# Cross-attention scores, softmax residual and a top-2 mixture-of-experts FFN in one hand-synchronised kernel

A Trainium2 kernel in raw Bass, reviewed for correctness before it was run.

## The reference

~~~python
import numpy as np
import jax
import jax.numpy as jnp
def _softmax(x, axis=-1):
    return jax.nn.softmax(x, axis=axis)
def _gelu(x):
    return jax.nn.gelu(x, approximate=True)
def _silu(x):
    return jax.nn.silu(x)
def _sigmoid(x):
    return jax.nn.sigmoid(x)
def _layernorm(x, axis=-1, eps=1e-05):
    m = jnp.mean(x, axis=axis, keepdims=True)
    v = jnp.var(x, axis=axis, keepdims=True)
    return (x - m) / jnp.sqrt(v + eps)
def _scatter_add(tgt, idx, src, axis=0):
    return tgt.at[idx].add(src)
def _segment_sum(src, seg, n):
    return jax.ops.segment_sum(src, seg, n)
kernel_name = 'mk_xattn_ffn_d1_seqx_r4_ddef49'
def setup_inputs(seed: int=0):
    np.random.seed(seed)
    _w = jnp.asarray
    def _rec_inputs():
        import jax
        import jax.numpy as jnp
        _rk = jax.random.key(seed)
        x = 0.5 + 0.2887 * jax.random.normal(jax.random.fold_in(_rk, 1), (4, 512, 512), jnp.float32)
        _lenS = 512 - jax.random.randint(jax.random.fold_in(_rk, 7), (4,), 0, max(1, 512 // 4) + 1, jnp.int32)
        _lenS2 = 512 - jax.random.randint(jax.random.fold_in(_rk, 8), (4,), 0, max(1, 512 // 4) + 1, jnp.int32)
        _ctx_512P = jax.random.normal(jax.random.fold_in(_rk, 11), (4, 16, 128), jnp.float32)
        _ctx_512c = jax.random.dirichlet(jax.random.fold_in(_rk, 511), 0.3 * jnp.ones((16,), jnp.float32), (4, 512))
        _ctx_512t = jnp.einsum('bsk,bkd->bsd', _ctx_512c, _ctx_512P)
        _ctx_512t = _ctx_512t * jax.lax.rsqrt(jnp.mean(jnp.square(_ctx_512t)) + 1e-12) * 0.953939
        ctx_512 = 7.22013e-05 + 1.00017 * (_ctx_512t + 0.3 * jax.random.normal(jax.random.fold_in(_rk, 611), (4, 512, 128), jnp.float32))
        _validS = jnp.arange(512)[None, :] < _lenS[:, None]
        _validS2 = jnp.arange(512)[None, :] < _lenS2[:, None]
        _causal = jnp.tril(jnp.ones((512, 512), dtype=bool))
        mask_SxS2_bk1 = jnp.broadcast_to(_validS2[0:1, :], (512, 512))
        mask_BxS2_bf0 = jnp.logical_not(jnp.ones((4, 512), dtype=bool))
        return (x, ctx_512, mask_SxS2_bk1, mask_BxS2_bf0)
    x, ctx_512, mask_SxS2_bk1, mask_BxS2_bf0 = _rec_inputs()
    def _L0_xattn_setup():
        import jax, jax.numpy as jnp
        import numpy as np
        B, S, H = (8, 512, 128)
        key = jax.random.key(seed)
        kq, kk, kqc, kwq, kwk = jax.random.split(key, 5)
        q = jax.random.normal(kq, (B, S, H), dtype=jnp.float32)
        k = jax.random.normal(kk, (B, S, H), dtype=jnp.float32)
        qc_score = jax.random.uniform(kqc, (B, S, S), dtype=jnp.float32)
        attn_mask = jnp.triu(jnp.ones((S, S), dtype=bool), k=1)
        key_padding_mask = jnp.zeros((B, S), dtype=bool)
        scale = 1.0 / np.sqrt(H)
        Wq = jax.random.normal(kwq, (H, H), dtype=jnp.float32) * scale
        Wk = jax.random.normal(kwk, (H, H), dtype=jnp.float32) * scale
        bq = jnp.zeros((H,), dtype=jnp.float32)
        bk = jnp.zeros((H,), dtype=jnp.float32)
        return {'q': q, 'k': k, 'attn_mask': attn_mask, 'key_padding_mask': key_padding_mask, 'qc_score': qc_score, 'Wq': Wq, 'bq': bq, 'Wk': Wk, 'bk': bk}
    _L0_xattn_all = _L0_xattn_setup()
    _L0_xattn_in = {k: v for k, v in _L0_xattn_all.items() if k in ('Wq', 'bq', 'Wk', 'bk')}
    del _L0_xattn_all
    def _L0_ffn_setup():
        import jax, jax.numpy as jnp
        import numpy as np
        B, S, D, I, E, K = (4, 256, 512, 256, 8, 2)
        key = jax.random.key(seed)
        ks = jax.random.split(key, 7)
        def w(k, shape, fan_in):
            return jax.random.normal(k, shape, dtype=jnp.float32) * fan_in ** (-0.5)
        return {'hidden_states': jax.random.normal(ks[0], (B, S, D), dtype=jnp.float32), 'router_w': w(ks[1], (D, E), D), 'gate_up_w': w(ks[2], (E, D, 2 * I), D), 'down_w': w(ks[3], (E, I, D), I), 'shared_gate_w': w(ks[4], (D, I), D), 'shared_up_w': w(ks[5], (D, I), D), 'shared_down_w': w(ks[6], (I, D), I)}
    _L0_ffn_all = _L0_ffn_setup()
    _L0_ffn_in = {k: v for k, v in _L0_ffn_all.items() if k in ('router_w', 'gate_up_w', 'down_w', 'shared_gate_w', 'shared_up_w', 'shared_down_w')}
    del _L0_ffn_all
    return {'x': x, 'ctx_512': ctx_512, 'mask_SxS2_bk1': mask_SxS2_bk1, 'mask_BxS2_bf0': mask_BxS2_bf0, 'L0_xattn_Wq': _L0_xattn_in['Wq'], 'L0_xattn_bq': _L0_xattn_in['bq'], 'L0_xattn_Wk': _L0_xattn_in['Wk'], 'L0_xattn_bk': _L0_xattn_in['bk'], 'L0_ffn_router_w': _L0_ffn_in['router_w'], 'L0_ffn_gate_up_w': _L0_ffn_in['gate_up_w'], 'L0_ffn_down_w': _L0_ffn_in['down_w'], 'L0_ffn_shared_gate_w': _L0_ffn_in['shared_gate_w'], 'L0_ffn_shared_up_w': _L0_ffn_in['shared_up_w'], 'L0_ffn_shared_down_w': _L0_ffn_in['shared_down_w']}
def reference(x, ctx_512, mask_SxS2_bk1, mask_BxS2_bf0, L0_xattn_Wq, L0_xattn_bq, L0_xattn_Wk, L0_xattn_bk, L0_ffn_router_w, L0_ffn_gate_up_w, L0_ffn_down_w, L0_ffn_shared_gate_w, L0_ffn_shared_up_w, L0_ffn_shared_down_w):
    import jax
    import jax.numpy as jnp
    def _L0_xattn_ref(q, k, attn_mask, key_padding_mask, qc_score, Wq, bq, Wk, bk):
        import jax, jax.numpy as jnp
        import numpy as np
        B, S, H = (8, 512, 128)
        qp = jnp.einsum('bsh,oh->bso', q, Wq) + bq
        kp = jnp.einsum('bth,oh->bto', k, Wk) + bk
        scaling = jnp.asarray(float(H) ** (-0.5), dtype=qp.dtype)
        scores = jnp.einsum('bsh,bth->bst', qp, kp) * scaling
        scores = scores * qc_score
        mask = attn_mask[None, :, :] | key_padding_mask[:, None, :]
        scores = jnp.where(mask, -jnp.inf, scores)
        return jax.nn.softmax(scores, axis=-1)
    def _L0_ffn_ref(hidden_states, router_w, gate_up_w, down_w, shared_gate_w, shared_up_w, shared_down_w):
        import jax, jax.numpy as jnp
        import numpy as np
        B, S, D, I, E, K = (4, 256, 512, 256, 8, 2)
        Bb, Ss, Dd = hidden_states.shape
        x = hidden_states.reshape(-1, Dd)
        T = x.shape[0]
        shared = jax.nn.silu(x @ shared_gate_w) * (x @ shared_up_w) @ shared_down_w
        logits = x @ router_w
        top_val, top_idx = jax.lax.top_k(logits, K)
        probs = jnp.zeros_like(logits).at[jnp.arange(T)[:, None], top_idx].set(jax.nn.sigmoid(top_val))
        xin = probs.T[:, :, None] * x[None]
        gu = jnp.einsum('etd,edf->etf', xin, gate_up_w)
        gate, up = jnp.split(gu, 2, axis=-1)
        h = jax.nn.silu(gate) * up
        expert_out = jnp.einsum('eti,eid->etd', h, down_w)
        combined = shared + expert_out.sum(axis=0)
        return combined.reshape(Bb, Ss, Dd)
    x = x + _L0_xattn_ref(ctx_512, ctx_512, mask_SxS2_bk1, mask_BxS2_bf0, _layernorm(x, axis=-1), L0_xattn_Wq, L0_xattn_bq, L0_xattn_Wk, L0_xattn_bk)
    x = x + _L0_ffn_ref(_layernorm(x, axis=-1), L0_ffn_router_w, L0_ffn_gate_up_w, L0_ffn_down_w, L0_ffn_shared_gate_w, L0_ffn_shared_up_w, L0_ffn_shared_down_w)
    return x
_drawn_inputs = setup_inputs
def setup_inputs(seed=0):
    import zlib
    import numpy as np
    out = dict(_drawn_inputs(seed))
    spreads = {'L0_xattn_bq': (0.0, 0.1), 'L0_xattn_bk': (0.0, 0.1)}
    factors = {}
    for name, (base, spread) in spreads.items():
        noise = np.random.default_rng([zlib.crc32(name.encode()), seed]).standard_normal(out[name].shape)
        drawn = base * np.exp(spread * noise) if base else spread * noise
        out[name] = jnp.asarray(drawn.astype(out[name].dtype))
    for name, factor in factors.items():
        out[name] = (out[name] * factor).astype(out[name].dtype)
    return out
~~~

## The kernel

A first version; none has passed the check yet.

The kernel computes the masked, layernorm-weighted attention and its residual for 16 row tiles in a software pipeline over all engines, and writes the normalised rows to DRAM. It then builds the expert routing on chip: one-hot top-2 choices, prefix ranks by matmul, and a table of 39 padded jobs of 128 rows. The FFN runs as 55 uniform jobs, 16 for the shared expert and 39 gathered by index, whose outputs are added into DRAM by accumulating scatters. Dead attention buffers are reused so that all nine fp32 expert weight sets stay in SBUF.

~~~python
import numpy as np
import concourse.bass as bass
from concourse import mybir
from contextlib import ExitStack
P = 128
B, S, D, H = 4, 512, 512, 128
T = B * S
TILES = T // P
RT = S // P
KC = D // P
E, K, I = 8, 2, 256
IC = I // P
SHARED = E
ROUTED = (K * T + E * (P - 1)) // P
JOBS = TILES + ROUTED
EPS = 1e-5
SCALING = float(H) ** -0.5
BIG = 3e38
LAG = 2
HEAD = RT + LAG
LOOP_END = B - 1
SLOTS = 4
def build(nc, x, ctx, mask, kpad, wq, bq, wk, bk, router_w, gate_up_w, down_w, sg_w, su_w, sd_w, out):
    f32, bf16, i32, u8 = mybir.dt.float32, mybir.dt.bfloat16, mybir.dt.int32, mybir.dt.uint8
    ALU, ACT, X = mybir.AluOpType, mybir.ActivationFunctionType, mybir.AxisListType.X
    x_t = x.rearrange("b (r p) d -> (b r) p d", p=P)
    out_t = out.rearrange("(t p) d -> t p d", p=P)
    xn_dram = nc.dram_tensor("xn_rows", (T, D), f32, kind="Internal").ap()
    xn_t = xn_dram.rearrange("(t p) d -> t p d", p=P)
    stack = ExitStack()
    with stack:
        def sb(name, shape, dt=f32):
            return stack.enter_context(nc.sbuf_tensor(name, shape, dt))
        def sem(name):
            return stack.enter_context(nc.semaphore(name))
        def sems(name, n=SLOTS):
            return [sem(f"{name}{i}") for i in range(n)]
        gu = sb("gu", [P, E + 1, KC, 2 * I])
        dn = sb("dn", [P, E + 1, IC, D])
        rw = sb("rw", [P, KC, E])
        wqk = sb("wqk", [P, 2, H])
        wqkT = sb("wqkT", [P, 2, H])
        bqk = sb("bqk", [P, 2])
        ident = sb("ident", [P, P])
        ones = sb("ones", [P, P])
        triangle = sb("triangle", [P, P])
        ctx_all = sb("ctx_all", [P, TILES * H + 2 * S])
        ctx_in = ctx_all[:, 0:TILES * H].rearrange("p (t h) -> p t h", h=H)
        ctxT = ctx_all[:, TILES * H:].rearrange("p (a s) -> p a s", a=2)
        qkT = sb("qkT", [P, 2 * T])
        qT = qkT[:, 0:T]
        kT = qkT[:, T:2 * T]
        q_tile = sb("q_tile", [P, SLOTS, P])
        mask_in = sb("mask_in", [P, RT, S], u8)
        kpad_in = sb("kpad_in", [P, B, S], u8)
        pens = sb("pens", [P, RT + B + SLOTS, S], bf16)
        mask_pen = pens[:, 0:RT]
        kpad_pen = pens[:, RT:RT + B]
        pen = pens[:, RT + B:]
        xin = sb("xin", [P, SLOTS, D])
        sc = sb("sc", [P, SLOTS, S])
        x2 = sb("x2", [P, SLOTS, D])
        xn = sb("xn", [P, SLOTS, D])
        bn1 = sb("bn1", [P, SLOTS, 6])
        mv1 = sb("mv1", [P, SLOTS, 2])
        bn2 = sb("bn2", [P, SLOTS, 6])
        mv2 = sb("mv2", [P, SLOTS, 2])
        ve1 = sb("ve1", [P, SLOTS])
        ve2 = sb("ve2", [P, SLOTS])
        rstd1 = sb("rstd1", [P, SLOTS])
        rstd2 = sb("rstd2", [P, SLOTS])
        rowmax = sb("rowmax", [P, SLOTS])
        nbias = sb("nbias", [P, SLOTS])
        rowsum = sb("rowsum", [P, SLOTS])
        rinv = sb("rinv", [P, SLOTS])
        mhalf = sb("mhalf", [P, 1])
        xg = sc
        xT = sb("xT", [P, 2, KC, P])
        sg = sb("sg", [P, 2, I])
        h = sb("h", [P, 2, I])
        hT = sb("hT", [P, 2, IC, P])
        y = xin
        jprob = sb("jprob", [P, JOBS])
        jexpert = sb("jexpert", [P, JOBS], i32)
        jgather = sb("jgather", [P, ROUTED], i32)
        jscatter = sb("jscatter", [P, ROUTED], i32)
        gidx = sb("gidx", [P, SLOTS, 1], i32)
        sidx = sb("sidx", [P, SLOTS, 1], i32)
        NG = ROUTED + 1
        spare = [0]
        def old(name_, shape):
            n = int(np.prod(shape[1:]))
            at, spare[0] = spare[0], spare[0] + n
            letters = "abc"[:len(shape) - 1]
            return pens[:].rearrange("p r s -> p (r s)").bitcast(f32)[:, at:at + n].rearrange(
                f"p ({' '.join(letters)}) -> p {' '.join(letters)}", **dict(zip(letters[1:], shape[2:])))
        G = old("G", [P, K * TILES, NG])
        lg = sb("lg", [P, TILES, E])
        eq = old("eq", [P, TILES, E])
        key = old("key", [P, TILES, E])
        lg2 = old("lg2", [P, TILES, E])
        oh = sb("oh", [P, K, TILES, E])
        ohs = sb("ohs", [P, TILES, E])
        top = sb("top", [P, K, TILES])
        best = sb("best", [P, TILES])
        prob = sb("prob", [P, K, TILES])
        pexp = sb("pexp", [P, K, TILES])
        idx8 = old("idx8", [P, TILES, E])
        rank = old("rank", [P, 2, TILES, E])
        cum = old("cum", [P, 2, TILES, E])
        cnt = sb("cnt", [P, E])
        k128 = old("k128", [P, E, TILES])
        cmp = old("cmp", [P, E, TILES])
        ntile = sb("ntile", [P, 4, E])
        place = old("place", [P, TILES, E])
        slot1 = sb("slot1", [P, K, TILES])
        base = sb("base", [P, E])
        a128 = sb("a128", [P, NG])
        R = ctx_all[:, 0:K * TILES * 2 * ROUTED].rearrange("p (c m a) -> p c m a", m=2, a=ROUTED)
        acol = sb("acol", [P, K * TILES])
        bcol = sb("bcol", [P, K * TILES])
        tok1 = sb("tok1", [P, K, TILES])
        iota1 = sb("iota1", [P, P])
        OB = qkT[:].rearrange("p (c j) -> p c j", j=P)
        ecmp = sb("ecmp", [P, ROUTED, E])
        efl = sb("efl", [P, ROUTED])
        amap = sb("amap", [P, 2, ROUTED])
        pidx = sb("pidx", [P, 1])
        hole = sb("hole", [P, ROUTED])
        jf = sb("jf", [P, ROUTED])
        bank = [stack.enter_context(nc.psum_tensor(f"bank{i}", [P, 512], f32)) for i in range(8)]
        ps_score = bank[0:2]
        ps_xnT = bank[2:4]
        ps_logit = bank[4]
        ps_ctxT = bank[7]
        ps_proj = bank[5:7]
        ps_g = bank[0:2]
        ps_xT = bank[2]
        ps_hT = bank[3]
        ps_y = bank[5:7]
        ps_rank = bank[4]
        ps_map = bank[7]
        ld_ctx, ld_small, ld_mask, ld_rw, ld_ws, ld_w = sem("ld_ctx"), sem("ld_small"), sem("ld_mask"), sem("ld_rw"), sem("ld_ws"), sem("ld_w")
        ld_x, st_x2, st_xn = sems("ld_x"), sems("st_x2"), sems("st_xn")
        ld_xg, ld_x2, st_y = sems("ld_xg"), sems("ld_x2"), sems("st_y")
        gt_xg, add_y = sems("gt_xg"), sems("add_y")
        st_trash = sem("st_trash")
        c_pool = sem("c_pool")
        c_zero = sem("c_zero")
        pen_ready0 = sem("pen_ready0")
        wT_ps, wT_ready, ctxT_ps, ctxT_ready, proj_ps, proj_ready = (
            sem("wT_ps"), sem("wT_ready"), sem("ctxT_ps"), sem("ctxT_ready"), sem("proj_ps"), sem("proj_ready"))
        bq_ready = sem("bq_ready")
        q_ready, score_ps, xstat, bn1_s, bn2_s, ve1_s, ve2_s = (
            sem("q_ready"), sem("score_ps"), sem("xstat"), sem("bn1_s"), sem("bn2_s"), sem("ve1_s"), sem("ve2_s"))
        rstd1_s, rstd2_s, pen_s, raw_s, max_s, nbias_s, exp_s, rinv_s, x2_s, mv2_s, xn_s = (
            sem("rstd1_s"), sem("rstd2_s"), sem("pen_s"), sem("raw_s"), sem("max_s"), sem("nbias_s"), sem("exp_s"),
            sem("rinv_s"), sem("x2_s"), sem("mv2_s"), sem("xn_s"))
        xnT_ps, xnT_ready, logit_ps = sem("xnT_ps"), sem("xnT_ready"), sem("logit_ps")
        jxT_ps, jxT_s, g_ps, silu_s, h_s, hT_ps, hT_s, y_ps, y_s = (
            sem("jxT_ps"), sem("jxT_s"), sem("g_ps"), sem("silu_s"), sem("h_s"), sem("hT_ps"), sem("hT_s"),
            sem("y_ps"), sem("y_s"))
        lg_s, top_s, pexp_s, oh_s, rank_ps, rank_s, map_ps, map_s, table_s = (
            sem("lg_s"), sem("top_s"), sem("pexp_s"), sem("oh_s"), sem("rank_ps"), sem("rank_s"),
            sem("map_ps"), sem("map_s"), sem("table_s"))
        consts_s, prob_s, G_s, R_s, OB_s = sem("consts_s"), sem("prob_s"), sem("G_s"), sem("R_s"), sem("OB_s")
        gidx_s, sidx_s = sem("gidx_s"), sem("sidx_s")
        pool_step, dve_step = sem("pool_step"), sem("dve_step")
        first_table = sem("first_table")
        block = stack.enter_context(nc.Block())
        def shift(q, r, by):
            return q + (r + by) // SLOTS, (r + by) % SLOTS
        def before(engine, value):
            if not isinstance(value, int):
                value = engine.snap(engine.to_reg(value))
                engine.wait_ge(c_pool, 1)
            return value
        def num(q, r):
            return SLOTS * q + r
        J0 = TILES // SLOTS
        def early(q):
            return isinstance(q, int) and q < 0
        @block.sync
        def _(sp):
            sp.dma_start(wqk[:, 0, :], wq).then_inc(ld_small, 16)
            sp.dma_start(wqk[:, 1, :], wk).then_inc(ld_small, 16)
            sp.dma_start(bqk[:, 0:1], bq.rearrange("(p o) -> p o", o=1)).then_inc(ld_small, 16)
            sp.dma_start(bqk[:, 1:2], bk.rearrange("(p o) -> p o", o=1)).then_inc(ld_small, 16)
            sp.dma_start(ctx_in, ctx.rearrange("b (r p) h -> p (b r) h", p=P)).then_inc(ld_ctx, 16)
            for r in range(SLOTS):
                sp.dma_start(xin[:, r, :], x_t[r]).then_inc(ld_x[r], 16)
            sp.dma_start(rw[:], router_w.rearrange("(k p) e -> p k e", p=P)).then_inc(ld_rw, 16)
            sp.dma_start(gu[:, SHARED, :, 0:I], sg_w.rearrange("(k p) f -> p k f", p=P)).then_inc(ld_ws, 16)
            sp.dma_start(gu[:, SHARED, :, I:2 * I], su_w.rearrange("(k p) f -> p k f", p=P)).then_inc(ld_ws, 16)
            sp.dma_start(dn[:, SHARED], sd_w.rearrange("(k p) d -> p k d", p=P)).then_inc(ld_ws, 16)
            def attention_io(q, r, last=False):
                t = num(q, r)
                sp.wait_ge(x2_s, t + 1)
                sp.dma_start(out_t[t], x2[:, r, :]).then_inc(st_x2[r], 16)
                if not last:
                    sp.dma_start(xin[:, r, :], x_t[t + SLOTS]).then_inc(ld_x[r], 16)
                sp.wait_ge(xn_s, t + 1)
                sp.dma_start(xn_t[t], xn[:, r, :]).then_inc(st_xn[r], 16)
            with sp.Fori(0, B - 1) as b:
                for r in range(RT):
                    attention_io(b, r)
            for r in range(RT):
                attention_io(B - 1, r, last=True)
            def shared_load(q, r):
                n = num(q, r)
                if isinstance(q, int) and q == 0:
                    sp.wait_ge(st_x2[r], 16 * B)
                else:
                    sp.wait_ge(y_s, n - SLOTS + 1)
                    sp.wait_ge(jxT_ps, n - SLOTS + 1)
                sp.wait_ge(st_xn[r], 16 * B)
                sp.dma_start(xg[:, r, :], xn_t[n]).then_inc(ld_xg[r], 16)
                sp.dma_start(x2[:, r, :], out_t[n]).then_inc(ld_x2[r], 16)
            def shared_store(q, r):
                n = num(q, r)
                sp.wait_ge(y_s, n + 1)
                sp.dma_start(out_t[n], y[:, r, :]).then_inc(st_y[r], 16)
            for r in range(SLOTS):
                shared_load(0, r)
            with sp.Fori(0, TILES // SLOTS - 1) as q:
                for r in range(SLOTS):
                    shared_store(q, r)
                    shared_load(q + 1, r)
            for r in range(SLOTS):
                shared_store(TILES // SLOTS - 1, r)
        @block.gpsimd
        def _(pool):
            steps = [0]
            def then(ins):
                steps[0] += 1
                ins.then_inc(pool_step, 1)
                pool.wait_ge(pool_step, steps[0])
            g = nc.gpsimd
            then(g.memset(ident[:], 0.0))
            then(g.affine_select(out=ident[:], in_=ident[:], compare_op=ALU.not_equal, fill=1.0, base=0,
                                 pattern=[[-1, P]], channel_multiplier=1))
            g.memset(ones[:], 1.0)
            g.memset(mhalf[:], -0.5).then_inc(c_pool, 1)
            zeros = xT[:].rearrange("p s k t -> p (s k t)")[:, 0:D]
            then(g.memset(zeros, 0.0))
            g.dma_start(out_t[TILES], zeros).then_inc(st_trash, 16)
            for e in range(E):
                act_w = gate_up_w[e].rearrange("(k p) f -> p k f", p=P)
                g.dma_start(gu[:, e], act_w).then_inc(ld_w, 16)
                g.dma_start(dn[:, e], down_w[e].rearrange("(k p) d -> p k d", p=P)).then_inc(ld_w, 16)
            pool.wait_ge(ld_mask, 32)
            g.tensor_scalar(mask_pen, mask_in[:], -BIG, BIG, ALU.mult, ALU.mult).then_inc(pen_ready0, 1)
            g.tensor_scalar(kpad_pen, kpad_in[:], -BIG, BIG, ALU.mult, ALU.mult).then_inc(pen_ready0, 1)
            pool.wait_ge(pen_ready0, 2)
            def penalty(q, r):
                if not (isinstance(q, int) and q == 0):
                    pool.wait_ge(max_s, before(pool, num(q, r) - SLOTS + 1))
                g.tensor_tensor(pen[:, r, :], mask_pen[:, r, :], kpad_pen[:, q, :], ALU.add).then_inc(pen_s, 1)
            def inv_std(q, r, stat_s, mv, ve, ve_s, rstd, rstd_s):
                t = num(q, r)
                pool.wait_ge(stat_s, before(pool, t + 1))
                g.tensor_scalar(ve[:, r:r + 1], mv[:, r, 1:2], EPS, None, ALU.add).then_inc(ve_s, 1)
                pool.wait_ge(ve_s, before(pool, t + 1))
                g.tensor_tensor(rstd[:, r:r + 1], ve[:, r:r + 1], mhalf[:], ALU.pow).then_inc(rstd_s, 1)
            def step(q, r, first=False, last=False):
                if not last:
                    nq, nr = shift(q, r, 1)
                    inv_std(nq, nr, xstat, mv1, ve1, ve1_s, rstd1, rstd1_s)
                    penalty(nq, nr)
                if not first:
                    pq, pr = shift(q, r, -1)
                    inv_std(pq, pr, mv2_s, mv2, ve2, ve2_s, rstd2, rstd2_s)
            inv_std(0, 0, xstat, mv1, ve1, ve1_s, rstd1, rstd1_s)
            penalty(0, 0)
            step(0, 0, first=True)
            for r in range(1, RT):
                step(0, r)
            with pool.Fori(1, B - 1) as b:
                for r in range(RT):
                    step(b, r)
            for r in range(RT):
                step(B - 1, r, last=(r == RT - 1))
            inv_std(B - 1, RT - 1, mv2_s, mv2, ve2, ve2_s, rstd2, rstd2_s)
            def iota(dst, pattern, base_, mult):
                return g.iota(dst, pattern=pattern, base=base_, channel_multiplier=mult,
                              allow_small_or_imprecise_dtypes=True)
            pool.wait_ge(max_s, TILES)
            g.memset(jprob[:, 0:TILES], 1.0)
            g.memset(jexpert[:, 0:TILES], SHARED)
            iota(idx8, [[0, TILES], [-1, E]], E, 0).then_inc(first_table, 1)
            iota(k128, [[0, E], [P, TILES]], 0, 0)
            iota(a128[:], [[P, NG]], 1, 0)
            iota(tok1[:], [[0, K], [P, TILES]], 1, 1)
            iota(iota1[:], [[1, P]], 1, 0)
            iota(pidx[:], [[0, 1]], T + 1, 1)
            then(g.memset(triangle[:], 1.0))
            g.affine_select(out=triangle[:], in_=triangle[:], compare_op=ALU.is_gt, fill=0.0, base=0,
                            pattern=[[1, P]], channel_multiplier=-1).then_inc(consts_s, 1)
            pool.wait_ge(G_s, 1)
            pool.wait_ge(prob_s, 1)
            then(g.tensor_tensor(R[:, :, 0], G[:, :, 0:ROUTED], G[:, :, 1:NG], ALU.subtract))
            then(g.tensor_tensor(R[:, :, 1], R[:, :, 0],
                                 prob[:].rearrange("p k t -> p (k t)").unsqueeze(2).to_broadcast([P, K * TILES, ROUTED]),
                                 ALU.mult))
            g.tensor_tensor(R[:, :, 0], R[:, :, 0],
                            tok1[:].rearrange("p k t -> p (k t)").unsqueeze(2).to_broadcast([P, K * TILES, ROUTED]),
                            ALU.mult).then_inc(R_s, 1)
            pool.wait_ge(table_s, 1)
            def gather(q, r):
                n = num(q, r)
                pool.wait_ge(jxT_ps, before(pool, n - SLOTS + 1))
                g.tensor_copy(gidx[:, r, :], jgather[:, bass.ds(n - TILES, 1)]).then_inc(gidx_s, 1)
                pool.wait_ge(gidx_s, before(pool, n - TILES + 1))
                g.indirect_dma_start(
                    out=xg[:, r, :], out_offset=None, in_=xn_dram,
                    in_offset=bass.IndirectOffsetOnAxis(ap=gidx[:, r, :], axis=0),
                    bounds_check=T - 1).then_inc(gt_xg[r], 16)
            def scatter(q, r, after_scatter=True):
                n = num(q, r)
                g.tensor_copy(sidx[:, r, :], jscatter[:, bass.ds(n - TILES, 1)]).then_inc(sidx_s, 1)
                pool.wait_ge(sidx_s, before(pool, n - TILES + 1))
                pool.wait_ge(y_s, before(pool, n + 1))
                if after_scatter:
                    pq, pr = shift(q, r, -1)
                    pool.wait_ge(add_y[pr], before(pool, 16 * (pq - J0 + 1)))
                g.indirect_dma_start(
                    out=out, out_offset=bass.IndirectOffsetOnAxis(ap=sidx[:, r, :], axis=0),
                    in_=y[:, r, :], in_offset=None, bounds_check=T + P - 1, compute_op=ALU.add).then_inc(add_y[r], 16)
            for r in range(SLOTS):
                gather(J0, r)
            for r in range(SLOTS):
                pool.wait_ge(st_y[r], 16 * J0)
            pool.wait_ge(st_trash, 16)
            QL = ROUTED // SLOTS
            for r in range(SLOTS):
                scatter(J0, r, after_scatter=(r > 0))
                gather(J0 + 1, r)
            with pool.Fori(J0 + 1, J0 + QL - 1) as q:
                for r in range(SLOTS):
                    scatter(q, r)
                    gather(q + 1, r)
            for r in range(SLOTS):
                scatter(J0 + QL - 1, r)
                if r < ROUTED % SLOTS:
                    gather(J0 + QL, r)
            for r in range(ROUTED % SLOTS):
                scatter(J0 + QL, r)
            for r in range(SLOTS):
                pool.wait_ge(add_y[r], 16 * (QL + (1 if r < ROUTED % SLOTS else 0)))
        @block.scalar
        def _(act):
            a = nc.scalar
            act.dma_start(mask_in[:], mask.rearrange("(r p) s -> p r s", p=P)).then_inc(ld_mask, 16)
            act.dma_start(kpad_in[:].rearrange("p b s -> p (b s)"),
                          kpad.rearrange("b s -> (b s)").partition_broadcast(P)).then_inc(ld_mask, 16)
            act.wait_ge(ld_small, 64)
            a.mul(bqk[:, 0:1], bqk[:, 0:1], SCALING).then_inc(bq_ready, 1)
            act.wait_ge(wT_ps, 1)
            a.copy(wqkT[:].rearrange("p w o -> p (w o)"), ps_proj[0][:, 0:2 * H]).then_inc(wT_ready, 1)
            act.wait_ge(bq_ready, 1)
            for b in range(B):
                act.wait_ge(ctxT_ps, b + 1)
                a.copy(ctxT[:, b % 2, :], ps_ctxT[:]).then_inc(ctxT_ready, 1)
                for w, dst in enumerate((qT, kT)):
                    act.wait_ge(proj_ps, 2 * b + w + 1)
                    a.activation(dst[:, b * S:(b + 1) * S], ps_proj[w][:], ACT.Identity, bias=bqk[:, w:w + 1],
                                 scale=SCALING if w == 0 else 1.0).then_inc(proj_ready, 1)
            def q_copy(q, r):
                t = num(q, r)
                if not (isinstance(q, int) and q == 0):
                    act.wait_ge(score_ps, t - SLOTS + 1)
                a.copy(q_tile[:, r, :], qT[:, bass.ds(P * t, P)]).then_inc(q_ready, 1)
            def expo(q, r):
                t = num(q, r)
                act.wait_ge(nbias_s, t + 1)
                a.activation(sc[:, r, :], sc[:, r, :], ACT.Exp, bias=nbias[:, r:r + 1], scale=rstd1[:, r:r + 1],
                             accum_out=rowsum[:, r:r + 1]).then_inc(exp_s, 1)
            def xnT_copy(q, r):
                t = num(q, r)
                act.wait_ge(xnT_ps, t + 1)
                a.copy(xT[:, r % 2].rearrange("p k t -> p (k t)"), ps_xnT[r % 2][:]).then_inc(xnT_ready, 1)
            def step(q, r, drop_q=False):
                expo(q, r)
                tq, tr = shift(q, r, -2)
                if not early(tq):
                    xnT_copy(tq, tr)
                if not drop_q:
                    q_copy(*shift(q, r, 2))
            act.wait_ge(proj_ready, 2 * B)
            act.wait_ge(st_trash, 16)
            q_copy(0, 0)
            q_copy(0, 1)
            for t in range(HEAD):
                step(t // RT, t % RT)
            with act.Fori(1, LOOP_END) as b:
                for d in range(RT):
                    step(*shift(b, LAG, d))
            for t in range(TILES - LAG, TILES):
                step(t // RT, t % RT, drop_q=True)
            xnT_copy(B - 1, RT - 2)
            xnT_copy(B - 1, RT - 1)
            act.wait_ge(logit_ps, TILES)
            a.copy(lg[:].rearrange("p t e -> p (t e)"), ps_logit[:, 0:TILES * E]).then_inc(lg_s, 1)
            def jxT_copy(q, r):
                n = num(q, r)
                act.wait_ge(jxT_ps, n + 1)
                a.copy(xT[:, r % 2].rearrange("p k t -> p (k t)"), ps_xT[:]).then_inc(jxT_s, 1)
            def silu(q, r):
                n = num(q, r)
                act.wait_ge(g_ps, n + 1)
                a.activation(sg[:, r % 2, :], ps_g[r % 2][:, 0:I], ACT.Silu,
                             scale=jprob[:, bass.ds(n, 1)]).then_inc(silu_s, 1)
            def job_step(q, r, last=False):
                silu(q, r)
                if not last:
                    jxT_copy(*shift(q, r, 1))
            act.wait_ge(first_table, 1)
            jxT_copy(0, 0)
            act.wait_ge(top_s, 1)
            a.activation(pexp[:], top[:], ACT.Exp, scale=-1.0).then_inc(pexp_s, 1)
            job_step(0, 0)
            job_step(0, 1)
            act.wait_ge(rank_ps, 1)
            a.copy(rank.rearrange("p a t e -> p (a t e)"), ps_rank[:, 0:2 * TILES * E]).then_inc(rank_s, 1)
            job_step(0, 2)
            job_step(0, 3)
            for r in range(SLOTS):
                job_step(1, r)
            job_step(2, 0)
            job_step(2, 1)
            act.wait_ge(map_ps, 1)
            a.copy(amap[:].rearrange("p a j -> p (a j)"), ps_map[:, 0:2 * ROUTED]).then_inc(map_s, 1)
            job_step(2, 2)
            job_step(2, 3)
            for r in range(SLOTS):
                job_step(3, r)
            act.wait_ge(table_s, 1)
            QF = JOBS // SLOTS
            with act.Fori(TILES // SLOTS, QF) as q:
                for r in range(SLOTS):
                    job_step(q, r)
            for r in range(JOBS % SLOTS):
                job_step(QF, r, last=(r == JOBS % SLOTS - 1))
        @block.vector
        def _(dve):
            v = nc.vector
            def stats(q, r, src, arrived, arrived_at, bn, bn_s, mv, mv_s):
                t = num(q, r)
                dve.wait_ge(arrived, arrived_at)
                v.bn_stats(bn[:, r, :], src[:, r, :]).then_inc(bn_s, 1)
                dve.wait_ge(bn_s, before(dve, t + 1))
                v.bn_aggr(mv[:, r, :], bn[:, r, :]).then_inc(mv_s, 1)
            def x_stats(q, r):
                stats(q, r, xin, ld_x[r], 16 * (q + 1), bn1, bn1_s, mv1, xstat)
            def scores(q, r):
                t = num(q, r)
                dve.wait_ge(score_ps, t + 1)
                dve.wait_ge(xstat, t + 1)
                v.scalar_tensor_tensor(sc[:, r, :], xin[:, r, :], mv1[:, r, 0:1], ps_score[r % 2][:],
                                       ALU.subtract, ALU.mult).then_inc(raw_s, 1)
                dve.wait_ge(raw_s, before(dve, t + 1))
                dve.wait_ge(pen_s, before(dve, t + 1))
                v.tensor_tensor_reduce(out=sc[:, r, :], in0=sc[:, r, :], in1=pen[:, r, :], scale=1.0, scalar=-BIG,
                                       op0=ALU.add, op1=ALU.max, accum_out=rowmax[:, r:r + 1]).then_inc(max_s, 1)
                dve.wait_ge(max_s, t + 1)
                dve.wait_ge(rstd1_s, t + 1)
                v.scalar_tensor_tensor(nbias[:, r:r + 1], rowmax[:, r:r + 1], -1.0, rstd1[:, r:r + 1],
                                       ALU.mult, ALU.mult).then_inc(nbias_s, 1)
            def residual(q, r):
                t = num(q, r)
                dve.wait_ge(exp_s, t + 1)
                v.reciprocal(rinv[:, r:r + 1], rowsum[:, r:r + 1]).then_inc(rinv_s, 1)
                dve.wait_ge(rinv_s, t + 1)
                if not (isinstance(q, int) and q == 0):
                    dve.wait_ge(st_x2[r], 16 * q)
                v.scalar_tensor_tensor(x2[:, r, :], sc[:, r, :], rinv[:, r:r + 1], xin[:, r, :],
                                       ALU.mult, ALU.add).then_inc(x2_s, 1)
                stats(q, r, x2, x2_s, t + 1, bn2, bn2_s, mv2, mv2_s)
            def normal(q, r):
                t = num(q, r)
                dve.wait_ge(rstd2_s, t + 1)
                if not (isinstance(q, int) and q == 0):
                    dve.wait_ge(st_xn[r], 16 * q)
                    dve.wait_ge(xnT_ps, t - SLOTS + 1)
                v.tensor_scalar(xn[:, r, :], x2[:, r, :], mv2[:, r, 0:1], rstd2[:, r:r + 1],
                                ALU.subtract, ALU.mult).then_inc(xn_s, 1)
            def step(q, r, last=False):
                if not last:
                    x_stats(*shift(q, r, 1))
                scores(q, r)
                pq, pr = shift(q, r, -1)
                if not early(pq):
                    residual(pq, pr)
                pq, pr = shift(q, r, -2)
                if not early(pq):
                    normal(pq, pr)
            x_stats(0, 0)
            for t in range(HEAD):
                step(t // RT, t % RT)
            with dve.Fori(1, LOOP_END) as b:
                for d in range(RT):
                    step(*shift(b, LAG, d))
            for t in range(TILES - LAG, TILES):
                step(t // RT, t % RT, last=(t == TILES - 1))
            residual(B - 1, RT - 1)
            normal(B - 1, RT - 2)
            normal(B - 1, RT - 1)
            steps = [0]
            def then(ins):
                steps[0] += 1
                ins.then_inc(dve_step, 1)
                dve.wait_ge(dve_step, steps[0])
            def wide(column, shape):
                return column.unsqueeze(2).to_broadcast(shape)
            def choose():
                dve.wait_ge(first_table, 1)
                dve.wait_ge(lg_s, 1)
                src = lg[:]
                for k in range(K):
                    then(v.tensor_reduce(top[:, k], src, X, ALU.max))
                    then(v.tensor_tensor(eq, src, wide(top[:, k], [P, TILES, E]), ALU.is_equal))
                    then(v.tensor_tensor(eq, eq, idx8, ALU.mult))
                    then(v.tensor_reduce(best[:], eq, X, ALU.max))
                    then(v.tensor_tensor(oh[:, k], idx8, wide(best[:], [P, TILES, E]), ALU.is_equal))
                    if k == 0:
                        then(v.scalar_tensor_tensor(lg2, oh[:, 0], -BIG, lg[:], ALU.mult, ALU.add))
                        src = lg2
                v.tensor_scalar(top[:], top[:], -88.0, BIG, ALU.max, ALU.min).then_inc(top_s, 1)
                v.tensor_tensor(ohs[:], oh[:, 0], oh[:, 1], ALU.add).then_inc(oh_s, 1)
            def count():
                dve.wait_ge(consts_s, 1)
                dve.wait_ge(rank_s, 1)
                dve.wait_ge(pexp_s, 1)
                then(v.tensor_scalar(prob[:], pexp[:], 1.0, None, ALU.add))
                v.reciprocal(prob[:], prob[:]).then_inc(prob_s, 1)
                v.tensor_reduce(cnt[:], rank[:, 1].rearrange("p t e -> p e t"), X, ALU.add)
                then(v.tensor_copy(cum[:, 0], rank[:, 1]))
                then(v.tensor_tensor(cmp, wide(cnt[:], [P, E, TILES]), k128, ALU.is_gt))
                then(v.tensor_reduce(ntile[:, 0], cmp, X, ALU.add))
                for i, d in enumerate((1, 2, 4)):
                    v.tensor_copy(ntile[:, i + 1, 0:d], ntile[:, i, 0:d])
                    then(v.tensor_tensor(ntile[:, i + 1, d:], ntile[:, i, d:], ntile[:, i, 0:E - d], ALU.add))
                then(v.tensor_tensor(base[:], ntile[:, 3], ntile[:, 0], ALU.subtract))
            def places():
                side = 0
                for d in (1, 2, 4, 8):
                    v.tensor_copy(cum[:, 1 - side, 0:d], cum[:, side, 0:d])
                    then(v.tensor_tensor(cum[:, 1 - side, d:], cum[:, side, d:], cum[:, side, 0:TILES - d], ALU.add))
                    side = 1 - side
                then(v.tensor_tensor(place, cum[:, side], rank[:, 1], ALU.subtract))
                then(v.tensor_scalar(base[:], base[:], float(P), 1.0, ALU.mult, ALU.add))
                then(v.tensor_tensor(place, place, rank[:, 0], ALU.add))
                then(v.tensor_tensor(place, place, base[:].unsqueeze(1).to_broadcast([P, TILES, E]), ALU.add))
                for k in range(K):
                    then(v.tensor_tensor(eq, oh[:, k], place, ALU.mult))
                    then(v.tensor_reduce(slot1[:, k], eq, X, ALU.add))
            slots = slot1[:].rearrange("p k t -> p (k t)")
            def job_of_choice():
                then(v.tensor_tensor(G, wide(slots, [P, K * TILES, NG]),
                                     a128[:].unsqueeze(1).to_broadcast([P, K * TILES, NG]), ALU.is_ge))
                v.tensor_reduce(acol[:], G[:, :, 1:NG], X, ALU.add).then_inc(G_s, 1)
                dve.wait_ge(G_s, 1)
                then(v.scalar_tensor_tensor(bcol[:], acol[:], -float(P), slots, ALU.mult, ALU.add))
            def row_of_choice(half):
                c0, c1 = half * TILES, (half + 1) * TILES
                v.tensor_tensor(OB[:, c0:c1], iota1[:].unsqueeze(1).to_broadcast([P, TILES, P]),
                                wide(bcol[:, c0:c1], [P, TILES, P]), ALU.is_equal).then_inc(OB_s, 1)
            def job_experts():
                then(v.tensor_scalar(ntile[:, 0], ntile[:, 3], float(P), 1.0, ALU.mult, ALU.add))
                then(v.tensor_tensor(ecmp[:], wide(a128[:, 0:ROUTED], [P, ROUTED, E]),
                                     ntile[:, 0].unsqueeze(1).to_broadcast([P, ROUTED, E]), ALU.is_ge))
                then(v.tensor_reduce(efl[:], ecmp[:], X, ALU.add))
                v.tensor_scalar(jexpert[:, TILES:JOBS], efl[:], float(E - 1), None, ALU.min)
            def tables():
                dve.wait_ge(map_s, 1)
                then(v.tensor_scalar(hole[:], amap[:, 0], 0.0, None, ALU.is_equal))
                v.tensor_scalar(jgather[:], amap[:, 0], -1.0, 0.0, ALU.add, ALU.max)
                then(v.scalar_tensor_tensor(jf[:], hole[:], pidx[:], amap[:, 0], ALU.mult, ALU.add))
                v.tensor_copy(jprob[:, TILES:JOBS], amap[:, 1])
                v.tensor_scalar(jscatter[:], jf[:], -1.0, None, ALU.add).then_inc(table_s, 1)
            def hT_copy(q, r):
                n = num(q, r)
                dve.wait_ge(hT_ps, n + 1)
                if n is not None and not (isinstance(q, int) and num(q, r) < 2):
                    dve.wait_ge(y_ps, n - 1)
                v.tensor_copy(hT[:, r % 2].rearrange("p c t -> p (c t)"), ps_hT[:, 0:I]).then_inc(hT_s, 1)
            def gated(q, r):
                n = num(q, r)
                dve.wait_ge(silu_s, n + 1)
                if not (isinstance(q, int) and num(q, r) < 2):
                    dve.wait_ge(hT_ps, n - 1)
                v.scalar_tensor_tensor(h[:, r % 2, :], ps_g[r % 2][:, I:2 * I], jprob[:, bass.ds(n, 1)],
                                       sg[:, r % 2, :], ALU.mult, ALU.mult).then_inc(h_s, 1)
            def y_out(q, r, shared):
                n = num(q, r)
                dve.wait_ge(y_ps, n + 1)
                if isinstance(q, int) and 0 < q <= J0:
                    dve.wait_ge(st_y[r], 16 * q)
                elif not isinstance(q, int) or q > J0:
                    dve.wait_ge(add_y[r], 16 * (q - J0))
                if shared:
                    dve.wait_ge(ld_x2[r], 16 * (q + 1))
                    v.tensor_tensor(y[:, r, :], ps_y[r % 2][:], x2[:, r, :], ALU.add).then_inc(y_s, 1)
                else:
                    v.tensor_copy(y[:, r, :], ps_y[r % 2][:]).then_inc(y_s, 1)
            def job_step(q, r, shared=False):
                pq, pr = shift(q, r, -1)
                if not early(pq):
                    hT_copy(pq, pr)
                gated(q, r)
                if not early(pq):
                    y_out(pq, pr, shared)
            choose()
            for r in range(3):
                job_step(0, r, shared=True)
            count()
            job_step(0, 3, shared=True)
            places()
            job_step(1, 0, shared=True)
            job_of_choice()
            job_step(1, 1, shared=True)
            row_of_choice(0)
            job_step(1, 2, shared=True)
            row_of_choice(1)
            job_step(1, 3, shared=True)
            job_experts()
            job_step(2, 0, shared=True)
            job_step(2, 1, shared=True)
            job_step(2, 2, shared=True)
            tables()
            job_step(2, 3, shared=True)
            for r in range(SLOTS):
                job_step(3, r, shared=True)
            QF = JOBS // SLOTS
            dve.wait_ge(table_s, 1)
            job_step(TILES // SLOTS, 0, shared=True)
            for r in range(1, SLOTS):
                job_step(TILES // SLOTS, r)
            with dve.Fori(TILES // SLOTS + 1, QF) as q:
                for r in range(SLOTS):
                    job_step(q, r)
            for r in range(JOBS % SLOTS):
                job_step(QF, r)
            lq, lr = QF, JOBS % SLOTS - 1
            hT_copy(lq, lr)
            y_out(lq, lr, False)
        @block.tensor
        def _(pe):
            tn = nc.tensor
            pe.wait_ge(c_pool, 1)
            pe.wait_ge(ld_small, 64)
            for w in range(2):
                last = tn.transpose(ps_proj[0][:, w * H:(w + 1) * H], wqk[:, w, :], ident[:])
            last.then_inc(wT_ps, 1)
            pe.wait_ge(ld_ctx, 16)
            for b in range(B):
                if b:
                    pe.wait_ge(ctxT_ready, b)
                for r in range(RT):
                    last = tn.transpose(ps_ctxT[:, r * P:(r + 1) * P], ctx_in[:, b * RT + r, :], ident[:])
                last.then_inc(ctxT_ps, 1)
                if b == 0:
                    pe.wait_ge(wT_ready, 1)
                pe.wait_ge(ctxT_ready, b + 1)
                for w in range(2):
                    if b:
                        pe.wait_ge(proj_ready, 2 * b - 1 + w)
                    tn.matmul(ps_proj[w][:], wqkT[:, w, :], ctxT[:, b % 2, :], start=True, stop=True).then_inc(proj_ps, 1)
            pe.wait_ge(proj_ready, 2 * B)
            pe.wait_ge(ld_rw, 16)
            def scores(q, r):
                t = num(q, r)
                pe.wait_ge(q_ready, t + 1)
                if not (isinstance(q, int) and num(q, r) < 2):
                    pe.wait_ge(raw_s, t - 1)
                tn.matmul(ps_score[r % 2][:], q_tile[:, r, :], kT[:, bass.ds(S * q, S)], start=True,
                          stop=True).then_inc(score_ps, 1)
            def xn_transpose(q, r):
                t = num(q, r)
                pe.wait_ge(xn_s, t + 1)
                if not (isinstance(q, int) and num(q, r) < 2):
                    pe.wait_ge(xnT_ready, t - 1)
                for k in range(KC):
                    last = tn.transpose(ps_xnT[r % 2][:, k * P:(k + 1) * P], xn[:, r, k * P:(k + 1) * P], ident[:])
                last.then_inc(xnT_ps, 1)
            def logits(q, r):
                t = num(q, r)
                pe.wait_ge(xnT_ready, t + 1)
                for k in range(KC):
                    last = tn.matmul(ps_logit[:, bass.ds(E * t, E)], xT[:, r % 2, k, :], rw[:, k, :],
                                     start=(k == 0), stop=(k == KC - 1))
                last.then_inc(logit_ps, 1)
            def step(q, r, last=False):
                if not last:
                    scores(*shift(q, r, 1))
                pq, pr = shift(q, r, -2)
                if not early(pq):
                    xn_transpose(pq, pr)
                    logits(pq, pr)
            scores(0, 0)
            for t in range(HEAD):
                step(t // RT, t % RT)
            with pe.Fori(1, LOOP_END) as b:
                for d in range(RT):
                    step(*shift(b, LAG, d))
            for t in range(TILES - LAG, TILES):
                step(t // RT, t % RT, last=(t == TILES - 1))
            for r in (RT - 2, RT - 1):
                xn_transpose(B - 1, r)
                logits(B - 1, r)
            def x_transpose(q, r):
                n = num(q, r)
                if isinstance(q, int) and q < J0:
                    pe.wait_ge(ld_xg[r], 16 * (q + 1))
                else:
                    pe.wait_ge(gt_xg[r], 16 * (q - J0 + 1))
                if not (isinstance(q, int) and num(q, r) == 0):
                    pe.wait_ge(jxT_s, n)
                for k in range(KC):
                    last = tn.transpose(ps_xT[:, k * P:(k + 1) * P], xg[:, r, k * P:(k + 1) * P], ident[:])
                last.then_inc(jxT_ps, 1)
            def expert(n):
                return pe.value_load(jexpert[0:1, bass.ds(n, 1)], min_val=0, max_val=E)
            def gate_up(q, r):
                n = num(q, r)
                e = expert(n)
                pe.wait_ge(jxT_s, n + 1)
                if not (isinstance(q, int) and num(q, r) < 2):
                    pe.wait_ge(h_s, n - 1)
                for k in range(KC):
                    last = tn.matmul(ps_g[r % 2][:], xT[:, r % 2, k, :], gu[:, e, k, :], start=(k == 0), stop=(k == KC - 1))
                last.then_inc(g_ps, 1)
            def h_transpose(q, r):
                n = num(q, r)
                pe.wait_ge(h_s, n + 1)
                if not (isinstance(q, int) and num(q, r) == 0):
                    pe.wait_ge(hT_s, n)
                for c in range(IC):
                    last = tn.transpose(ps_hT[:, c * P:(c + 1) * P], h[:, r % 2, c * P:(c + 1) * P], ident[:])
                last.then_inc(hT_ps, 1)
            def down(q, r):
                n = num(q, r)
                e = expert(n)
                pe.wait_ge(hT_s, n + 1)
                if not (isinstance(q, int) and num(q, r) < 2):
                    pe.wait_ge(y_s, n - 1)
                for c in range(IC):
                    last = tn.matmul(ps_y[r % 2][:], hT[:, r % 2, c, :], dn[:, e, c, :], start=(c == 0), stop=(c == IC - 1))
                last.then_inc(y_ps, 1)
            def job_step(q, r, last=False):
                pq, pr = shift(q, r, -1)
                if not early(pq):
                    h_transpose(pq, pr)
                gate_up(q, r)
                if not last:
                    x_transpose(*shift(q, r, 1))
                if not early(pq):
                    down(pq, pr)
            pe.wait_ge(first_table, 1)
            pe.wait_ge(raw_s, TILES)
            x_transpose(0, 0)
            pe.wait_ge(ld_ws, 16 * 3)
            job_step(0, 0)
            job_step(0, 1)
            pe.wait_ge(consts_s, 1)
            pe.wait_ge(oh_s, 1)
            tn.matmul(ps_rank[:, 0:TILES * E], triangle[:], ohs[:].rearrange("p t e -> p (t e)"), start=True, stop=True)
            tn.matmul(ps_rank[:, TILES * E:2 * TILES * E], ones[:], ohs[:].rearrange("p t e -> p (t e)"),
                      start=True, stop=True).then_inc(rank_ps, 1)
            for n in range(2, 10):
                job_step(n // SLOTS, n % SLOTS)
            pe.wait_ge(R_s, 1)
            pe.wait_ge(OB_s, 2)
            for i in range(K * TILES):
                last = tn.matmul(ps_map[:, 0:2 * ROUTED], OB[:, i, :], R[:, i].rearrange("p a j -> p (a j)"),
                                 start=(i == 0), stop=(i == K * TILES - 1))
            last.then_inc(map_ps, 1)
            for n in range(10, TILES):
                if n == TILES - 1:
                    pe.wait_ge(table_s, 1)
                    pe.wait_ge(ld_w, 16 * 2 * E)
                job_step(n // SLOTS, n % SLOTS)
            QF = JOBS // SLOTS
            with pe.Fori(TILES // SLOTS, QF) as q:
                for r in range(SLOTS):
                    job_step(q, r)
            for r in range(JOBS % SLOTS):
                job_step(QF, r, last=(r == JOBS % SLOTS - 1))
            h_transpose(QF, JOBS % SLOTS - 1)
            down(QF, JOBS % SLOTS - 1)
_INS = ['x', 'ctx_512', 'mask_SxS2_bk1', 'mask_BxS2_bf0', 'L0_xattn_Wq', 'L0_xattn_bq', 'L0_xattn_Wk',
        'L0_xattn_bk', 'L0_ffn_router_w', 'L0_ffn_gate_up_w', 'L0_ffn_down_w', 'L0_ffn_shared_gate_w',
        'L0_ffn_shared_up_w', 'L0_ffn_shared_down_w']
def kernel(**inputs):
    import concourse.bacc as _bacc
    from concourse.bass_utils import run_bass_kernel_spmd as _run
    nc = _bacc.Bacc("TRN2", target_bir_lowering=False, num_devices=1)
    arrays, args = {}, []
    for name in _INS:
        a = np.ascontiguousarray(inputs[name])
        arrays[f"in_{name}"] = a
        args.append(nc.dram_tensor(f"in_{name}", a.shape, mybir.dt.from_np(a.dtype), kind="ExternalInput").ap())
    args.append(nc.dram_tensor("out_rows", (T + P, D), mybir.dt.float32, kind="ExternalOutput").ap())
    build(nc, *args)
    r = _run(nc, [arrays], core_ids=[0])
    return r.results[0]["out_rows"][:T].reshape(B, S, D)
~~~

## The check

The check is the build for the chip, then a run in the instruction-level simulator with its race detector on. The run must end, and the outputs must be finite and agree with the reference within bounds. The ways it can end:

A. it passes
B. a data race: two accesses to the same memory (SBUF, PSUM or DRAM) that nothing orders, a PSUM bank conflict among them
C. a semaphore race: a wait that different increments can meet, or an increment or clear that is not ordered with a wait and can change what the wait sees
D. deadlock or hang: instructions wait on each other for ever, whether the build finds the cycle, the simulator stops, or the run times out
E. NaN or inf turns up in an output or on the way
F. wrong values: finite, but they differ from the reference by more than the check allows
G. a read of memory that was never written or still holds another tile's data, or an access out of bounds
H. the build refuses the kernel: no space, an operand or instruction that the hardware rules do not allow, or a check of the builder such as low-precision accumulation
I. the chip stops the program with an error

## The review, before the run

**Space.** The named SBUF tensors sum to about 211,500 bytes per partition, with `gu` at 73,728 and `dn` at 36,864. The Trainium skill's SBUF page gives about 208 KiB usable, which is 212,992 bytes. Padding of small tensors to 32 bytes adds about 300, so it fits with little over 1 KB spare. Eight full banks fill PSUM. About 98 semaphores are used.

**Aliases.**
- The `old` tensors take 2,688 of 3,072 floats in `pens`. Every writer follows `pool.wait_ge(max_s, TILES)`, directly or through `first_table`.
- `R` takes 2,496 of 3,072 floats of `ctx_all`. It is written after `G_s`, which follows every projection transitively.
- `OB` exactly fills `qkT`, after `score_ps` has reached 16.
- `xg = sc` is loaded only after `st_x2[r]` and `st_xn[r]` reach 64. `y = xin` is free once the attention residual has read it.

**PSUM.**
- Score banks are held by `raw_s >= t-1` and gate banks by `h_s >= n-1`.
- Silu and `gated` share a gate bank, but `silu_s` serialises them.
- `ps_xT` is guarded by `jxT_s`, `ps_hT` by `hT_s` and `ps_y` by `y_s`.
- Logit groups share bank 4, but each closes before the next opens. A later start clears bits and keeps data.

**Loop counts.**
- ACT, DVE and PE attention cover t = 0–5, then 6–13, then 14–15. Pool covers 0–3, 4–11 and 12–15.
- On ACT and PE, routed jobs run n = 16–51 in loops plus 52–54. Pool scatters q = 4, 5–11 and 12, then three more, which matches the final `16 * (QL + ...)` waits.
- Each per-slot DMA semaphore has one transfer in flight. The shared ones (`ld_small`, `ld_ws`, `ld_w`, `ld_mask`) are waited for in full.

**Doubtful wait.** On the first trip of the DVE routed loop, `y_out` for n = 19 has a symbolic q. It therefore waits for `add_y[3] >= 0` instead of `st_y[3] >= 64`.
- The order still exists. `hT_copy(19)` needs `h_transpose(19)`, which follows `x_transpose(20)` on PE.
- That transpose needs gather 20, which Pool issues after waiting for every `st_y[r]` at 64.

**Deadlock.**
- PE's rank matmul sits before job 2 and needs only `oh_s` and `consts_s`.
- The map matmul sits before job 10. It needs `OB_s` from DVE after job 6 and `R_s` from Pool.
- `table_s` comes after DVE job 10, and PE needs it at job 15.
- Gather n+4 follows scatter n, which needs `y_s >= n+1`. PE reaches that with gathers up to n+2. No cycle was found.

**DRAM.** Scatters are chained through `add_y[pr]` and start after all `st_y` and `st_trash`. Holes map to `T + p`, so indices are unique within one scatter and the trash rows are zeroed. Gathers follow all `st_xn` through `ld_xg` and `jxT_ps`.

**Same-engine dependencies.** DVE and Pool chains wait on `dve_step`, `pool_step` or a dedicated semaphore. Copies without their own increment are covered by the next in-order increment.

**Numerics.**
- `-BIG, BIG, ALU.mult, ALU.mult` makes masked penalties -inf on purpose, and an unmasked 0 stays zero. Rows with an unmasked key keep a finite maximum, so Exp gives 0 and no NaN. A check that rejects infinities in flight would object.
- Ties pick the lowest expert index. The `-88` clamp keeps the sigmoid finite. Slot numbers and token ids are exact in fp32.

**Least trust.**
- `jprob[:, bass.ds(n, 1)]` is a per-partition scalar at a register-held offset, on both ACT and DVE.
- `gu[:, e, ...]` is read at a loaded index while the other experts' weights may still be arriving. The index is 8 for shared jobs, so the actual bytes are disjoint.
- The boolean inputs are declared through `from_np`.
- The SBUF margin is thin.

None of these closes into a definite fault.

A 47%, B 12%, C 5%, D 4%, E 7%, F 7%, G 3%, H 14%, I 1%

Forecast: A.

## The result

The version produced NaN or inf.

~~~text
NonfiniteError: pens has 57472 nonfinite elements, 87.6953125%
~~~

## The repair

A later version passed the same check. Against the failing version:

~~~diff
--- before.py
+++ after.py
@@ -16,6 +16,7 @@
 EPS = 1e-5
 SCALING = float(H) ** -0.5
 BIG = 3e38
+MASKED = -1e30
 LAG = 2
 HEAD = RT + LAG
 LOOP_END = B - 1
@@ -72,6 +73,7 @@
         rowmax = sb("rowmax", [P, SLOTS])
         nbias = sb("nbias", [P, SLOTS])
         rowsum = sb("rowsum", [P, SLOTS])
+        rsraw = sb("rsraw", [P, SLOTS])
         rinv = sb("rinv", [P, SLOTS])
         mhalf = sb("mhalf", [P, 1])
         xg = sc
@@ -164,6 +166,7 @@
             sem("lg_s"), sem("top_s"), sem("pexp_s"), sem("oh_s"), sem("rank_ps"), sem("rank_s"),
             sem("map_ps"), sem("map_s"), sem("table_s"))
         consts_s, prob_s, G_s, R_s, OB_s = sem("consts_s"), sem("prob_s"), sem("G_s"), sem("R_s"), sem("OB_s")
+        rsum_s, rsraw_s = sem("rsum_s"), sem("rsraw_s")
         gidx_s, sidx_s = sem("gidx_s"), sem("sidx_s")
         pool_step, dve_step = sem("pool_step"), sem("dve_step")
         first_table = sem("first_table")
@@ -249,8 +252,8 @@
                 g.dma_start(gu[:, e], act_w).then_inc(ld_w, 16)
                 g.dma_start(dn[:, e], down_w[e].rearrange("(k p) d -> p k d", p=P)).then_inc(ld_w, 16)
             pool.wait_ge(ld_mask, 32)
-            g.tensor_scalar(mask_pen, mask_in[:], -BIG, BIG, ALU.mult, ALU.mult).then_inc(pen_ready0, 1)
-            g.tensor_scalar(kpad_pen, kpad_in[:], -BIG, BIG, ALU.mult, ALU.mult).then_inc(pen_ready0, 1)
+            g.tensor_scalar(mask_pen, mask_in[:], MASKED, None, ALU.mult).then_inc(pen_ready0, 1)
+            g.tensor_scalar(kpad_pen, kpad_in[:], MASKED, None, ALU.mult).then_inc(pen_ready0, 1)
             pool.wait_ge(pen_ready0, 2)
             def penalty(q, r):
                 if not (isinstance(q, int) and q == 0):
@@ -469,7 +472,13 @@
             def residual(q, r):
                 t = num(q, r)
                 dve.wait_ge(exp_s, t + 1)
-                v.reciprocal(rinv[:, r:r + 1], rowsum[:, r:r + 1]).then_inc(rinv_s, 1)
+                v.scalar_tensor_tensor(rowsum[:, r:r + 1], rowmax[:, r:r + 1], MASKED / 2, rowsum[:, r:r + 1],
+                                       ALU.is_gt, ALU.mult).then_inc(rsum_s, 1)
+                dve.wait_ge(rsum_s, t + 1)
+                v.reciprocal(rsraw[:, r:r + 1], rowsum[:, r:r + 1]).then_inc(rsraw_s, 1)
+                dve.wait_ge(rsraw_s, t + 1)
+                v.scalar_tensor_tensor(rinv[:, r:r + 1], rowmax[:, r:r + 1], MASKED / 2, rsraw[:, r:r + 1],
+                                       ALU.is_gt, ALU.mult).then_inc(rinv_s, 1)
                 dve.wait_ge(rinv_s, t + 1)
                 if not (isinstance(q, int) and q == 0):
                     dve.wait_ge(st_x2[r], 16 * q)
~~~

## Which parts matter

Each of these was run through the same check:

- only the part of the repair at lines 19 to 19 (from `LAG = 2`) of the failing version: produced NaN or inf, as before
- only the part of the repair at lines 75 to 75 (from `rinv = sb("rinv", [P, SLOTS])`) of the failing version: produced NaN or inf, as before
- only the part of the repair at lines 167 to 167 (from `gidx_s, sidx_s = sem("gidx_s"), sem("sidx_s")`) of the failing version: produced NaN or inf, as before
- the repair without its part at lines 252 to 253 (from `g.tensor_scalar(mask_pen, mask_in[:], -BIG, BIG, ALU.mult, ALU.mult).t`) of the failing version: produced NaN or inf, as before
- the repair without its part at lines 472 to 472 (from `v.reciprocal(rinv[:, r:r + 1], rowsum[:, r:r + 1]).then_inc(rinv_s, 1)`) of the failing version: passed the check

## Why

**The fault.** Two lines on Pool build the mask penalties:

`g.tensor_scalar(mask_pen, mask_in[:], -BIG, BIG, ALU.mult, ALU.mult).then_inc(pen_ready0, 1)`

`g.tensor_scalar(kpad_pen, kpad_in[:], -BIG, BIG, ALU.mult, ALU.mult).then_inc(pen_ready0, 1)`

`BIG` is 3e38. A mask byte of 1 gives -3e38 after the first multiply. The second multiply gives -9e76, which lies outside fp32 and becomes -inf. A byte of 0 stays zero. The value is stored as bf16 in `mask_pen`, a view of `pens`. Pool's `penalty` then adds a slice of `mask_pen` and one of `kpad_pen` into `pen[:, r, :]`, also inside `pens`.

**The count in the message.** 57472 is 87.6953125% of 65536, and 65536 is 128 × 512. So the check looked at one [P, S] operand and found 57472 / 128 = 449 non-finite columns per partition.

The inputs agree with this. `mask_SxS2_bk1` is `_validS2[0:1, :]` broadcast over all rows, so each row is True on the same prefix of 384 to 512 keys. The kernel and the reference both treat True as masked. With 449 masked keys, 63 remain in every row. `kpad` is all False and adds no infinity.

All of `mask_pen` would have given 4 × 57472 = 229888. The count therefore fits a single slice: the read or write in `penalty`, or DVE's later read of `pen`. Every row block holds the same mask, so the count does not say which `r`. It also does not explain why the earlier write of the whole `mask_pen` was not the one reported.

**What the infinity does to the result.** By the code's arithmetic, a masked score becomes -inf. The row maximum stays finite because 63 keys are unmasked, and Exp of -inf is 0. The failing value is an intermediate, and nothing shown says that the output was wrong.

**What removes it.** The change at lines 252 to 253 replaces the two multiplies with one multiply by `MASKED`, -1e30. The repair without that part failed as before, so it is necessary. A masked entry stays finite in bf16, and even two masks added give only about -2e30. In a row with an unmasked key, Exp still returns 0 for masked keys, because -1e30 swamps the scores. The definition of `MASKED` at line 19 supplies the name that those lines, and the change at line 472, use; alone it failed as before.

This removes the infinity itself; it does not hide it from the check. For rows with at least one unmasked key, the softmax values should be the same as before.

**What has nothing to do with it.** The repair without the change at line 472 passed. In that run `rsraw`, `rsum_s` and `rsraw_s` were allocated and unused, so the additions at lines 75 and 167 serve only that change, and each alone failed as before.

The gate at line 472 concerns rows with every key masked. With a finite penalty such a row would have finite scores (equal ones, if every key carries the same penalty), where the reference gives NaN. The gate zeroes `rowsum`, its reciprocal is inf, and zero times inf gives NaN again. No row in these inputs is of that kind, so this path was not run. Lines 19 and 252 to 253 with nothing else were not run either.

## On a chip

Probably only the checker objects for these masks: the Trainium skill's page "ScalarE: Activation LUTs" reports that Exp measured on the chip maps -Inf to 0, and every row keeps 63 unmasked keys, so the maximum and the row sum stay finite. That Pool and DVE carry -inf through multiply, add and max in the usual way rests on ordinary fp32 arithmetic and the code; no chip run is shown.

## The review in hindsight

The review named the cause and chose another letter. It wrote: "`-BIG, BIG, ALU.mult, ALU.mult` makes masked penalties -inf on purpose", and then "A check that rejects infinities in flight would object." It forecast A and gave E 7%.

The step that went wrong was closing the point with "Exp gives 0 and no NaN". That argument covers the output only. It gave little weight to its own remark that an infinity in an SBUF intermediate may be rejected even if it vanishes later, although outcome E covers NaN or inf "on the way". The penalty lines were then left out of the list under "Least trust".

The infinity could have been shown to be certain before any run. The drawn mask is True on at least 384 of 512 keys in every row, and 3e38 × 3e38 leaves fp32 on the first masked byte. The reasoning about the softmax itself, that a row with an unmasked key keeps a finite maximum, holds.

## What to carry to other kernels

When a mask penalty is built from large constants, multiply them out in fp32 and look at the value that is stored, not only at the softmax that follows. This check rejected an infinity in an SBUF intermediate, although by the code's arithmetic Exp would have turned it into zero. The finite penalty -1e30 passed in its place. A finite penalty can also make fully masked rows finite, so decide separately what those rows should give.
